# First version of a raw-semaphore recommender kernel: embedding gathers, two pairwise interaction layers with split-precision matmuls, and a three-layer top network

A Trainium2 kernel in raw Bass, reviewed for correctness before it was run.

## The reference

~~~python
import numpy as np
import jax
import jax.numpy as jnp
def _softmax(x, axis=-1):
    return jax.nn.softmax(x, axis=axis)
def _gelu(x):
    return jax.nn.gelu(x, approximate=True)
def _silu(x):
    return jax.nn.silu(x)
def _sigmoid(x):
    return jax.nn.sigmoid(x)
def _layernorm(x, axis=-1, eps=1e-05):
    m = jnp.mean(x, axis=axis, keepdims=True)
    v = jnp.var(x, axis=axis, keepdims=True)
    return (x - m) / jnp.sqrt(v + eps)
def _scatter_add(tgt, idx, src, axis=0):
    return tgt.at[idx].add(src)
def _segment_sum(src, seg, n):
    return jax.ops.segment_sum(src, seg, n)
kernel_name = 'mk_dlrm_tower_d1_rec_r8_d70751'
def setup_inputs(seed: int=0):
    np.random.seed(seed)
    _w = jnp.asarray
    def _rec_inputs():
        import jax
        import jax.numpy as jnp
        _tk = jax.random.key(seed)
        dense_ctx = jax.random.normal(jax.random.fold_in(_tk, 190), (1024, 16), jnp.float32)
        ids = jnp.stack([jax.random.randint(jax.random.fold_in(_tk, 200 + f), (1024,), 0, v, jnp.int32) for f, v in enumerate([1250, 12500, 125000, 1000, 125000, 1250, 125000, 1250, 125000, 1000, 125000, 1250, 125000, 125000, 1250, 1250, 125000, 1000, 125000, 1000, 12500, 1000, 1000, 125000, 1250, 125000, 125000, 12500, 1250, 1000, 1250, 125000, 125000, 1250, 1250, 1000, 12500, 12500, 1250])], axis=1)
        tbl_0 = 0.05 * jax.random.normal(jax.random.fold_in(_tk, 500 + 0), (1250, 16), jnp.float32)
        tbl_1 = 0.05 * jax.random.normal(jax.random.fold_in(_tk, 500 + 1), (12500, 16), jnp.float32)
        tbl_2 = 0.05 * jax.random.normal(jax.random.fold_in(_tk, 500 + 2), (125000, 16), jnp.float32)
        tbl_3 = 0.05 * jax.random.normal(jax.random.fold_in(_tk, 500 + 3), (1000, 16), jnp.float32)
        tbl_4 = 0.05 * jax.random.normal(jax.random.fold_in(_tk, 500 + 4), (125000, 16), jnp.float32)
        tbl_5 = 0.05 * jax.random.normal(jax.random.fold_in(_tk, 500 + 5), (1250, 16), jnp.float32)
        tbl_6 = 0.05 * jax.random.normal(jax.random.fold_in(_tk, 500 + 6), (125000, 16), jnp.float32)
        tbl_7 = 0.05 * jax.random.normal(jax.random.fold_in(_tk, 500 + 7), (1250, 16), jnp.float32)
        tbl_8 = 0.05 * jax.random.normal(jax.random.fold_in(_tk, 500 + 8), (125000, 16), jnp.float32)
        tbl_9 = 0.05 * jax.random.normal(jax.random.fold_in(_tk, 500 + 9), (1000, 16), jnp.float32)
        tbl_10 = 0.05 * jax.random.normal(jax.random.fold_in(_tk, 500 + 10), (125000, 16), jnp.float32)
        tbl_11 = 0.05 * jax.random.normal(jax.random.fold_in(_tk, 500 + 11), (1250, 16), jnp.float32)
        tbl_12 = 0.05 * jax.random.normal(jax.random.fold_in(_tk, 500 + 12), (125000, 16), jnp.float32)
        tbl_13 = 0.05 * jax.random.normal(jax.random.fold_in(_tk, 500 + 13), (125000, 16), jnp.float32)
        tbl_14 = 0.05 * jax.random.normal(jax.random.fold_in(_tk, 500 + 14), (1250, 16), jnp.float32)
        tbl_15 = 0.05 * jax.random.normal(jax.random.fold_in(_tk, 500 + 15), (1250, 16), jnp.float32)
        tbl_16 = 0.05 * jax.random.normal(jax.random.fold_in(_tk, 500 + 16), (125000, 16), jnp.float32)
        tbl_17 = 0.05 * jax.random.normal(jax.random.fold_in(_tk, 500 + 17), (1000, 16), jnp.float32)
        tbl_18 = 0.05 * jax.random.normal(jax.random.fold_in(_tk, 500 + 18), (125000, 16), jnp.float32)
        tbl_19 = 0.05 * jax.random.normal(jax.random.fold_in(_tk, 500 + 19), (1000, 16), jnp.float32)
        tbl_20 = 0.05 * jax.random.normal(jax.random.fold_in(_tk, 500 + 20), (12500, 16), jnp.float32)
        tbl_21 = 0.05 * jax.random.normal(jax.random.fold_in(_tk, 500 + 21), (1000, 16), jnp.float32)
        tbl_22 = 0.05 * jax.random.normal(jax.random.fold_in(_tk, 500 + 22), (1000, 16), jnp.float32)
        tbl_23 = 0.05 * jax.random.normal(jax.random.fold_in(_tk, 500 + 23), (125000, 16), jnp.float32)
        tbl_24 = 0.05 * jax.random.normal(jax.random.fold_in(_tk, 500 + 24), (1250, 16), jnp.float32)
        tbl_25 = 0.05 * jax.random.normal(jax.random.fold_in(_tk, 500 + 25), (125000, 16), jnp.float32)
        tbl_26 = 0.05 * jax.random.normal(jax.random.fold_in(_tk, 500 + 26), (125000, 16), jnp.float32)
        tbl_27 = 0.05 * jax.random.normal(jax.random.fold_in(_tk, 500 + 27), (12500, 16), jnp.float32)
        tbl_28 = 0.05 * jax.random.normal(jax.random.fold_in(_tk, 500 + 28), (1250, 16), jnp.float32)
        tbl_29 = 0.05 * jax.random.normal(jax.random.fold_in(_tk, 500 + 29), (1000, 16), jnp.float32)
        tbl_30 = 0.05 * jax.random.normal(jax.random.fold_in(_tk, 500 + 30), (1250, 16), jnp.float32)
        tbl_31 = 0.05 * jax.random.normal(jax.random.fold_in(_tk, 500 + 31), (125000, 16), jnp.float32)
        tbl_32 = 0.05 * jax.random.normal(jax.random.fold_in(_tk, 500 + 32), (125000, 16), jnp.float32)
        tbl_33 = 0.05 * jax.random.normal(jax.random.fold_in(_tk, 500 + 33), (1250, 16), jnp.float32)
        tbl_34 = 0.05 * jax.random.normal(jax.random.fold_in(_tk, 500 + 34), (1250, 16), jnp.float32)
        tbl_35 = 0.05 * jax.random.normal(jax.random.fold_in(_tk, 500 + 35), (1000, 16), jnp.float32)
        tbl_36 = 0.05 * jax.random.normal(jax.random.fold_in(_tk, 500 + 36), (12500, 16), jnp.float32)
        tbl_37 = 0.05 * jax.random.normal(jax.random.fold_in(_tk, 500 + 37), (12500, 16), jnp.float32)
        tbl_38 = 0.05 * jax.random.normal(jax.random.fold_in(_tk, 500 + 38), (1250, 16), jnp.float32)
        _rk = jax.random.fold_in(_tk, 7)
        W_top1 = 0.0693375 * jax.random.normal(jax.random.fold_in(_tk, 801), (208, 512), jnp.float32)
        W_top2 = 0.0441942 * jax.random.normal(jax.random.fold_in(_tk, 802), (512, 256), jnp.float32)
        W_top3 = 0.0625 * jax.random.normal(jax.random.fold_in(_tk, 803), (256, 1), jnp.float32)
        b_top1 = jnp.zeros((512,), jnp.float32)
        b_top2 = jnp.zeros((256,), jnp.float32)
        return (dense_ctx, ids, tbl_0, tbl_1, tbl_2, tbl_3, tbl_4, tbl_5, tbl_6, tbl_7, tbl_8, tbl_9, tbl_10, tbl_11, tbl_12, tbl_13, tbl_14, tbl_15, tbl_16, tbl_17, tbl_18, tbl_19, tbl_20, tbl_21, tbl_22, tbl_23, tbl_24, tbl_25, tbl_26, tbl_27, tbl_28, tbl_29, tbl_30, tbl_31, tbl_32, tbl_33, tbl_34, tbl_35, tbl_36, tbl_37, tbl_38, W_top1, b_top1, W_top2, b_top2, W_top3)
    dense_ctx, ids, tbl_0, tbl_1, tbl_2, tbl_3, tbl_4, tbl_5, tbl_6, tbl_7, tbl_8, tbl_9, tbl_10, tbl_11, tbl_12, tbl_13, tbl_14, tbl_15, tbl_16, tbl_17, tbl_18, tbl_19, tbl_20, tbl_21, tbl_22, tbl_23, tbl_24, tbl_25, tbl_26, tbl_27, tbl_28, tbl_29, tbl_30, tbl_31, tbl_32, tbl_33, tbl_34, tbl_35, tbl_36, tbl_37, tbl_38, W_top1, b_top1, W_top2, b_top2, W_top3 = _rec_inputs()
    def _L0_rec_setup():
        import jax, jax.numpy as jnp
        import numpy as np
        key = jax.random.key(seed)
        k1, k2, k3 = jax.random.split(key, 3)
        B, F0, D = (1024, 39, 16)
        L = 128
        hash_x = jax.random.normal(k1, (B, F0, D), dtype=jnp.float32)
        W0 = jax.random.normal(k2, (F0 * F0, L), dtype=jnp.float32) * 0.05
        W1 = jax.random.normal(k3, (F0 * (L // 2), L), dtype=jnp.float32) * 0.05
        return {'hash_x': hash_x, 'W0': W0, 'W1': W1}
    _L0_rec_all = _L0_rec_setup()
    _L0_rec_in = {k: v for k, v in _L0_rec_all.items() if k in ('W0', 'W1')}
    del _L0_rec_all
    return {'dense_ctx': dense_ctx, 'ids': ids, 'tbl_0': tbl_0, 'tbl_1': tbl_1, 'tbl_2': tbl_2, 'tbl_3': tbl_3, 'tbl_4': tbl_4, 'tbl_5': tbl_5, 'tbl_6': tbl_6, 'tbl_7': tbl_7, 'tbl_8': tbl_8, 'tbl_9': tbl_9, 'tbl_10': tbl_10, 'tbl_11': tbl_11, 'tbl_12': tbl_12, 'tbl_13': tbl_13, 'tbl_14': tbl_14, 'tbl_15': tbl_15, 'tbl_16': tbl_16, 'tbl_17': tbl_17, 'tbl_18': tbl_18, 'tbl_19': tbl_19, 'tbl_20': tbl_20, 'tbl_21': tbl_21, 'tbl_22': tbl_22, 'tbl_23': tbl_23, 'tbl_24': tbl_24, 'tbl_25': tbl_25, 'tbl_26': tbl_26, 'tbl_27': tbl_27, 'tbl_28': tbl_28, 'tbl_29': tbl_29, 'tbl_30': tbl_30, 'tbl_31': tbl_31, 'tbl_32': tbl_32, 'tbl_33': tbl_33, 'tbl_34': tbl_34, 'tbl_35': tbl_35, 'tbl_36': tbl_36, 'tbl_37': tbl_37, 'tbl_38': tbl_38, 'W_top1': W_top1, 'b_top1': b_top1, 'W_top2': W_top2, 'b_top2': b_top2, 'W_top3': W_top3, 'L0_rec_W0': _L0_rec_in['W0'], 'L0_rec_W1': _L0_rec_in['W1']}
def reference(dense_ctx, ids, tbl_0, tbl_1, tbl_2, tbl_3, tbl_4, tbl_5, tbl_6, tbl_7, tbl_8, tbl_9, tbl_10, tbl_11, tbl_12, tbl_13, tbl_14, tbl_15, tbl_16, tbl_17, tbl_18, tbl_19, tbl_20, tbl_21, tbl_22, tbl_23, tbl_24, tbl_25, tbl_26, tbl_27, tbl_28, tbl_29, tbl_30, tbl_31, tbl_32, tbl_33, tbl_34, tbl_35, tbl_36, tbl_37, tbl_38, W_top1, b_top1, W_top2, b_top2, W_top3, L0_rec_W0, L0_rec_W1):
    import jax
    import jax.numpy as jnp
    def _L0_rec_ref(hash_x, W0, W1):
        import jax, jax.numpy as jnp
        import numpy as np
        x0 = hash_x
        B, F0, D = x0.shape
        L = W0.shape[1]
        z0 = jnp.einsum('bid,bjd->bdij', x0, x0).reshape(B, D, F0 * F0)
        cur0 = jax.nn.relu(jnp.einsum('bdk,kl->bld', z0, W0))
        next_h, direct0 = jnp.split(cur0, 2, axis=1)
        Fk = next_h.shape[1]
        z1 = jnp.einsum('bid,bjd->bdij', x0, next_h).reshape(B, D, F0 * Fk)
        cur1 = jax.nn.relu(jnp.einsum('bdk,kl->bld', z1, W1))
        result = jnp.concatenate([direct0, cur1], axis=1)
        return jnp.sum(result, axis=-1)
    e = jnp.stack([tbl_0[ids[:, 0]], tbl_1[ids[:, 1]], tbl_2[ids[:, 2]], tbl_3[ids[:, 3]], tbl_4[ids[:, 4]], tbl_5[ids[:, 5]], tbl_6[ids[:, 6]], tbl_7[ids[:, 7]], tbl_8[ids[:, 8]], tbl_9[ids[:, 9]], tbl_10[ids[:, 10]], tbl_11[ids[:, 11]], tbl_12[ids[:, 12]], tbl_13[ids[:, 13]], tbl_14[ids[:, 14]], tbl_15[ids[:, 15]], tbl_16[ids[:, 16]], tbl_17[ids[:, 17]], tbl_18[ids[:, 18]], tbl_19[ids[:, 19]], tbl_20[ids[:, 20]], tbl_21[ids[:, 21]], tbl_22[ids[:, 22]], tbl_23[ids[:, 23]], tbl_24[ids[:, 24]], tbl_25[ids[:, 25]], tbl_26[ids[:, 26]], tbl_27[ids[:, 27]], tbl_28[ids[:, 28]], tbl_29[ids[:, 29]], tbl_30[ids[:, 30]], tbl_31[ids[:, 31]], tbl_32[ids[:, 32]], tbl_33[ids[:, 33]], tbl_34[ids[:, 34]], tbl_35[ids[:, 35]], tbl_36[ids[:, 36]], tbl_37[ids[:, 37]], tbl_38[ids[:, 38]]], axis=1)
    z = _L0_rec_ref(e, L0_rec_W0, L0_rec_W1)
    z = z.reshape(z.shape[0], -1)
    h = jnp.concatenate([z, dense_ctx], axis=1)
    h = jnp.maximum(h @ W_top1 + b_top1, 0.0)
    h = jnp.maximum(h @ W_top2 + b_top2, 0.0)
    y = h @ W_top3
    return y
_drawn_inputs = setup_inputs
def setup_inputs(seed=0):
    import zlib
    import numpy as np
    out = dict(_drawn_inputs(seed))
    spreads = {'b_top1': (0.0, 0.8), 'b_top2': (0.0, 0.449)}
    factors = {'tbl_0': 8.0,
     'tbl_1': 8.0,
     'tbl_2': 8.0,
     'tbl_3': 8.0,
     'tbl_4': 8.0,
     'tbl_5': 8.0,
     'tbl_6': 8.0,
     'tbl_7': 8.0,
     'tbl_8': 8.0,
     'tbl_9': 8.0,
     'tbl_10': 8.0,
     'tbl_11': 8.0,
     'tbl_12': 8.0,
     'tbl_13': 8.0,
     'tbl_14': 8.0,
     'tbl_15': 8.0,
     'tbl_16': 8.0,
     'tbl_17': 8.0,
     'tbl_18': 8.0,
     'tbl_19': 8.0,
     'tbl_20': 8.0,
     'tbl_21': 8.0,
     'tbl_22': 8.0,
     'tbl_23': 8.0,
     'tbl_24': 8.0,
     'tbl_25': 8.0,
     'tbl_26': 8.0,
     'tbl_27': 8.0,
     'tbl_28': 8.0,
     'tbl_29': 8.0,
     'tbl_30': 8.0,
     'tbl_31': 8.0,
     'tbl_32': 8.0,
     'tbl_33': 8.0,
     'tbl_34': 8.0,
     'tbl_35': 8.0,
     'tbl_36': 8.0,
     'tbl_37': 8.0,
     'tbl_38': 8.0,
     'L0_rec_W1': 8.0}
    for name, (base, spread) in spreads.items():
        noise = np.random.default_rng([zlib.crc32(name.encode()), seed]).standard_normal(out[name].shape)
        drawn = base * np.exp(spread * noise) if base else spread * noise
        out[name] = jnp.asarray(drawn.astype(out[name].dtype))
    for name, factor in factors.items():
        out[name] = (out[name] * factor).astype(out[name].dtype)
    return out
~~~

## The kernel

A first version; none has passed the check yet.

The kernel gathers 39 embedding rows per sample and splits them into three bf16 parts. It uses exact selection matmuls to replicate fields into PSUM, so that DVE can form the pairwise products of both interaction layers. Each product is split into a rounded float32r part and a remainder, and three matmuls accumulate near-fp32 results. One static event list drives PE, ACT, DVE and Pool: PE fills five events ahead, the subtractions are shared between DVE and Pool, and blocks 1 to 5 run in a hardware loop. The pooled features then go through the dense top network.

~~~python
from contextlib import ExitStack
import numpy as np
import concourse.bass as bass
from concourse import mybir
ALU = mybir.AluOpType
ACT = mybir.ActivationFunctionType
AX = mybir.AxisListType
F32 = mybir.dt.float32
F32R = mybir.dt.float32r
BF16 = mybir.dt.bfloat16
I32 = mybir.dt.int32
P = 128
BATCH, FIELDS, DIM, MAPS = 1024, 39, 16, 128
NEXT = MAPS // 2
DENSE, TOP1, TOP2 = 16, 512, 256
BLOCKS = BATCH // P
HALVES = 2
TILES = BLOCKS * HALVES
DT = DIM // HALVES
COLS = DT * P
BANK = 512
NB = COLS // BANK
SHIFTS = FIELDS // 2 + 1
REP = 3
ROWS0 = REP * FIELDS
CH0 = -(-SHIFTS // REP)
CH1 = -(-FIELDS // 2)
PARTS = 3
SELS = CH0 + CH1 + 1
SEL_COPY = CH0 + CH1
TILE_EVENTS = "11T11A11" + "01" * CH0 + "1" * (CH1 - 6 - CH0)
HEAD_EVENTS = "TA" + "0" * CH0
LOOK = 5
SUB_LAG = 2
NBUF = 6
RELU_LAG = LOOK
SUM_LAG = RELU_LAG + 2
POOL_SUBS = (13, 10)
GATHERS_ODD = 24
GATHER_SLOTS_ODD, GATHER_SLOTS_EVEN = 27, 18
SPLIT_AT = 21
def plan():
    events = []
    def add(kinds, tile):
        n = {"0": 0, "1": 0}
        for k in kinds:
            c = n.get(k, 0)
            if k in n:
                n[k] += 1
            events.append((k, tile if k == "1" else tile + 1, c))
    add(HEAD_EVENTS, -1)
    for t in range(TILES - 1):
        add(TILE_EVENTS, t)
    add("1" * CH1, TILES - 1)
    return events
def pairs():
    a = -np.ones((ROWS0, CH0), np.int64)
    b = -np.ones((ROWS0, CH0), np.int64)
    for s in range(SHIFTS):
        for f in range(FIELDS):
            g = (f + s) % FIELDS
            a[s % REP * FIELDS + f, s // REP] = f * FIELDS + g
            if s:
                b[s % REP * FIELDS + f, s // REP] = g * FIELDS + f
    return a, b
def selections():
    sel = np.zeros((PARTS, FIELDS, SELS, P), np.float32)
    for s in range(SHIFTS):
        for f in range(FIELDS):
            sel[:, (f + s) % FIELDS, s // REP, s % REP * FIELDS + f] = 1
    for f in range(FIELDS):
        sel[:, f, CH0 + f // 2, f % 2 * NEXT:f % 2 * NEXT + NEXT] = 1
        for r in range(REP):
            sel[:, f, SEL_COPY, r * FIELDS + f] = 1
    return sel.reshape(PARTS * FIELDS, SELS, P)
def build(nc, ids, tables, sel_in, w0a_in, w0b_in, w1_in, dense_in, top1_in, b1_in, top2_in, b2_in, top3_in, eye_in, out):
    events = plan()
    n_ev = len(events)
    head = len(HEAD_EVENTS)
    per_tile = len(TILE_EVENTS)
    per_block = HALVES * per_tile
    tile_at = [head + per_tile * t for t in range(TILES)]
    KR = PARTS * FIELDS
    steps_to, copies_to, dsubs_to, psubs_to = [], [], [], []
    on_pool = []
    n = [0, 0, 0, 0]
    for e, (kind, tile, c) in enumerate(events):
        step = kind in "01"
        at = (e - head) % per_tile
        par = (e - head) // per_tile % 2
        share = POOL_SUBS[par] if e >= head else CH0 - 3
        total = CH0 + CH1 if e >= head else CH0
        idx = sum(x in "01" for x in (TILE_EVENTS[:at] if e >= head else HEAD_EVENTS[:e]))
        if e >= tile_at[-1]:
            idx = e - tile_at[-1]
        pool = step and (idx * share) % total < share
        on_pool.append(pool)
        n[0] += step
        n[1] += not step
        n[2] += step and not pool
        n[3] += pool
        for k, to in enumerate((steps_to, copies_to, dsubs_to, psubs_to)):
            to.append(n[k])
    def per_block_of(to):
        return to[tile_at[4]] - to[tile_at[2]]
    B_EV, B_STEP, B_COPY = per_block, per_block_of(steps_to), per_block_of(copies_to)
    B_DSUB, B_PSUB = per_block_of(dsubs_to), per_block_of(psubs_to)
    last0 = {}
    last1 = {}
    for e, (kind, tile, c) in enumerate(events):
        if kind == "0":
            last0[tile] = e
        if kind == "1":
            last1[tile] = e
    first = {}
    for e, (kind, tile, c) in enumerate(events):
        first.setdefault((kind, tile), e)
    with ExitStack() as ctx:
        def sb(name, shape, dt=F32):
            return ctx.enter_context(nc.sbuf_tensor(name, shape, dt))
        def sem(name):
            return ctx.enter_context(nc.semaphore(name))
        ids_now = sb("ids_now", [P, FIELDS], I32)
        rows = sb("rows", [P, FIELDS * DIM])
        rest = sb("rest", [P, DIM, FIELDS])
        parts = sb("parts", [P, DIM, PARTS, FIELDS], BF16)
        xparts = sb("xparts", [KR, 2, COLS], BF16)
        work = sb("work", [P, SELS * P])
        xcopy = work[0:ROWS0, 0:COLS]
        hid = sb("hid", [P, 2, COLS])
        direct = work[:, COLS:2 * COLS]
        cur = work[:, 2 * COLS:3 * COLS]
        z = sb("z", [P, NBUF, COLS])
        zh = sb("zh", [P, NBUF, COLS], F32R)
        zl = sb("zl", [P, NBUF, COLS], F32R)
        wh = sb("wh", [P, CH0 + CH1, MAPS], F32R)
        wl = sb("wl", [P, CH0 + CH1, MAPS], F32R)
        sel = sb("sel", [KR, SELS, P], BF16)
        eye = sb("eye", [P, P], BF16)
        part_d = sb("part_d", [P, 2, P])
        part_c = sb("part_c", [P, 2, P])
        feat_c = sb("feat_c", [P, BATCH])
        feat_d = sb("feat_d", [P, BATCH])
        top1 = sb("top1", [P, 2, TOP1])
        top2 = sb("top2", [P, TOP1 // P, TOP2])
        top3 = sb("top3", [P, TOP2 // P])
        b1 = sb("b1", [P, TOP1 // P])
        b2 = sb("b2", [P, TOP2 // P])
        y_row = sb("y_row", [1, BATCH])
        stage_w1 = z[:, 0:3, :].rearrange("p a c -> p (a c)")[:, 0:CH1 * MAPS]
        stage_w0a = z[:, 3, 0:CH0 * MAPS]
        stage_w0b = z[:, 4, 0:CH0 * MAPS]
        stage_sel = work[0:KR, :]
        stage_eye = z[:, 5, 0:P]
        act1 = z[:, 0:TOP1 // P, :]
        act2 = z[:, TOP1 // P:TOP1 // P + TOP2 // P, :]
        psum = ctx.enter_context(nc.psum_tensor("psum", [P, 8, BANK], F32))
        slot = [psum[:, NB * s:NB * s + NB, :] for s in range(2)]
        acc = [psum[:, 4 + NB * s:4 + NB * s + NB, :] for s in range(2)]
        ids_loaded = sem("ids_loaded")
        w_loaded = sem("w_loaded")
        sel_loaded = sem("sel_loaded")
        top_loaded = sem("top_loaded")
        gathered = sem("gathered")
        split = sem("split")
        setup_v = sem("setup_v")
        w_ready = sem("w_ready")
        sel_ready = sem("sel_ready")
        filled = sem("filled")
        copied = sem("copied")
        multiplied = sem("multiplied")
        rounded = sem("rounded")
        low_v = sem("low_v")
        low_p = sem("low_p")
        summed = sem("summed")
        hid_ready = sem("hid_ready")
        direct_ready = sem("direct_ready")
        cur_ready = sem("cur_ready")
        direct_used = sem("direct_used")
        cur_used = sem("cur_used")
        feats = sem("feats")
        top1_mm = sem("top1_mm")
        top1_act = sem("top1_act")
        top2_mm = sem("top2_mm")
        top2_act = sem("top2_act")
        top3_mm = sem("top3_mm")
        y_ready = sem("y_ready")
        stored = sem("stored")
        block = ctx.enter_context(nc.Block())
        loop_from, loop_to = 1, BLOCKS - 2
        def timeline(engine, slots_of, before=None):
            for e in range(-LOOK, tile_at[2]):
                slots_of(e, 0)
            with engine.Fori(0, loop_to - loop_from) as i:
                for e in range(tile_at[2], tile_at[4]):
                    slots_of(e, i)
            for e in range(tile_at[2 * loop_to], n_ev + SUM_LAG + 4):
                slots_of(e, 0)
        def ev(e):
            return events[e] if 0 <= e < n_ev else (None, None, None)
        def block_of(e):
            t = -1 if e < head else min((e - head) // per_tile, TILES - 1)
            at = e if e < head else e - tile_at[t]
            return t % 2, at, (t - t % 2) // 2
        @block.sync
        def _(sp):
            def load_ids(b):
                sp.dma_start(ids_now[:], ids[b]).then_inc(ids_loaded, 16)
            load_ids(0)
            sp.dma_start(stage_sel, sel_in).then_inc(sel_loaded, 16)
            sp.dma_start(stage_eye, eye_in).then_inc(sel_loaded, 16)
            sp.dma_start(stage_w0a[0:ROWS0], w0a_in).then_inc(w_loaded, 16)
            sp.dma_start(stage_w0b[0:ROWS0], w0b_in).then_inc(w_loaded, 16)
            sp.dma_start(stage_w1, w1_in).then_inc(w_loaded, 16)
            sp.dma_start(top1[:], top1_in).then_inc(top_loaded, 16)
            sp.dma_start(top2[:], top2_in).then_inc(top_loaded, 16)
            sp.dma_start(top3[:], top3_in).then_inc(top_loaded, 16)
            sp.dma_start(b1[:], b1_in).then_inc(top_loaded, 16)
            sp.dma_start(b2[:], b2_in).then_inc(top_loaded, 16)
            sp.wait_ge(setup_v, 1)
            sp.dma_start(feat_d[0:DENSE, :], dense_in).then_inc(top_loaded, 16)
            with sp.Fori(1, BLOCKS) as b:
                sp.wait_ge(gathered, b * (16 * FIELDS))
                sp.dma_start(ids_now[:], ids[bass.ds(b, 1)].rearrange("a p f -> (a p) f")).then_inc(ids_loaded, 16)
            sp.wait_ge(y_ready, NB)
            sp.dma_start(out, y_row[:]).then_inc(stored, 16)
            sp.wait_ge(stored, 16)
        @block.gpsimd
        def _(pool):
            def gather(f):
                pool.indirect_dma_start(rows[:, f * DIM:(f + 1) * DIM], None, tables[f],
                                        bass.IndirectOffsetOnAxis(ap=ids_now[:, f:f + 1], axis=0)).then_inc(gathered, 16)
            def slots_of(e, i):
                odd, at, b = block_of(e)
                if e < 0:
                    return
                slots, lo, hi, blk = ((GATHER_SLOTS_ODD, 0, GATHERS_ODD, b + 2) if odd else
                                      (GATHER_SLOTS_EVEN, GATHERS_ODD, FIELDS, b + 1))
                if e < head:
                    slots = head
                if blk < BLOCKS and at < slots:
                    if odd and at == 0:
                        pool.wait_ge(ids_loaded, 16 * (blk + 1) + i * 16)
                        pool.wait_ge(split, 4 * blk - 3 + i * 4)
                        pool.wait_ge(split, 4 * blk - 2 + i * 4)
                    for f in range(lo + (hi - lo) * at // slots, lo + (hi - lo) * (at + 1) // slots):
                        gather(f)
                s = e - 1
                if 0 <= s < n_ev and on_pool[s]:
                    k = (steps_to[s] - 1) % NBUF
                    pool.wait_ge(rounded, steps_to[s] + i * B_STEP)
                    pool.tensor_tensor(zl[:, k, :], z[:, k, :], zh[:, k, :].bitcast(F32), ALU.subtract).then_inc(low_p, 1)
            pool.wait_ge(ids_loaded, 16)
            for f in range(FIELDS):
                gather(f)
            timeline(pool, slots_of)
        @block.vector
        def _(dve):
            rows_df = rows[:].rearrange("p (f d) -> p d f", d=DIM)
            def split_rows(n, b, i):
                if n == 0:
                    dve.wait_ge(gathered, 16 * FIELDS * (b + 1) + i * (16 * FIELDS))
                    if b > 0:
                        dve.wait_ge(filled, first["T", 2 * b - 1] + 1 + i * B_EV)
                else:
                    dve.wait_ge(split, 4 * b + n + i * 4)
                if n == 0:
                    ins = dve.tensor_copy(parts[:, :, 0, :], rows_df)
                elif n == 1:
                    ins = dve.tensor_tensor(rest[:], rows_df, parts[:, :, 0, :], ALU.subtract)
                elif n == 2:
                    ins = dve.tensor_copy(parts[:, :, 1, :], rest[:])
                else:
                    ins = dve.tensor_tensor(parts[:, :, 2, :], rest[:], parts[:, :, 1, :], ALU.subtract)
                ins.then_inc(split, 1)
            def multiply(e, i):
                kind, tile, c = events[e]
                k = (steps_to[e] - 1) % NBUF
                if steps_to[e] > NBUF:
                    o = max(x for x in range(e) if steps_to[x] == steps_to[e] - NBUF and events[x][0] in "01")
                    if on_pool[o]:
                        dve.wait_ge(low_p, psubs_to[o] + i * B_PSUB)
                    else:
                        dve.wait_ge(low_v, dsubs_to[o] + i * B_DSUB)
                if kind == "0":
                    if c == 0:
                        dve.wait_ge(copied, copies_to[first["A", tile]] + i * B_COPY)
                    dve.wait_ge(filled, e + 1 + i * B_EV)
                    src, other, to = slot[e % 2][0:ROWS0], xcopy, z[0:ROWS0, k, :]
                else:
                    if c == 0:
                        dve.wait_ge(hid_ready, tile + 1 + i * HALVES)
                    dve.wait_ge(filled, e + 1 + i * B_EV)
                    src, other, to = slot[e % 2], hid[:, tile % 2, :], z[:, k, :]
                dve.tensor_tensor(to, src.rearrange("p a b -> p (a b)"), other, ALU.mult).then_inc(multiplied, 1)
            def low(e, i):
                k = (steps_to[e] - 1) % NBUF
                r = ROWS0 if events[e][0] == "0" else P
                dve.wait_ge(rounded, steps_to[e] + i * B_STEP)
                dve.tensor_tensor(zl[0:r, k, :], z[0:r, k, :], zh[0:r, k, :].bitcast(F32), ALU.subtract).then_inc(low_v, 1)
            def sum_dims(src, part, feat, lo, tile, i, ready, used, n):
                dve.wait_ge(ready, tile + 1 + i * HALVES)
                if tile >= 2:
                    dve.wait_ge(feats, 2 * (tile // 2 - 1) + n + 1 + i * 2)
                dve.tensor_reduce(part[lo:P, tile % 2, :], src[lo:P, :].rearrange("p (d b) -> p b d", d=DT),
                                  AX.X, ALU.add).then_inc(used, 1)
                if tile % 2:
                    dve.wait_ge(used, tile + 1 + i * HALVES)
                    at = tile // 2 * P
                    to = feat[lo:P, at:at + P] if isinstance(i, int) else feat[lo:P, bass.ds(at + i * P, P)]
                    dve.tensor_tensor(to, part[lo:P, 0, :], part[lo:P, 1, :], ALU.add).then_inc(feats, 1)
            def slots_of(e, i):
                odd, at, b = block_of(e)
                if 0 <= e < n_ev and events[e][0] in "01":
                    multiply(e, i)
                s = e - SUB_LAG
                if 0 <= s < n_ev and events[s][0] in "01" and not on_pool[s]:
                    low(s, i)
                if e >= head and not odd and b + 1 < BLOCKS and SPLIT_AT <= at < SPLIT_AT + 4:
                    split_rows(at - SPLIT_AT, b + 1, i)
                for tile, last in last0.items():
                    if last + SUM_LAG == e:
                        sum_dims(direct, part_d, feat_d, NEXT, tile, i, direct_ready, direct_used, 0)
                for tile, last in last1.items():
                    if last + SUM_LAG == e:
                        sum_dims(cur, part_c, feat_c, 0, tile, i, cur_ready, cur_used, 1)
            dve.memset(feat_d[0:NEXT, :], 0.0).then_inc(setup_v, 1)
            split_rows(0, 0, 0)
            split_rows(1, 0, 0)
            split_rows(2, 0, 0)
            split_rows(3, 0, 0)
            dve.wait_ge(sel_loaded, 32)
            dve.tensor_copy(sel[:].rearrange("p s m -> p (s m)"), stage_sel)
            dve.tensor_copy(eye[:], stage_eye).then_inc(sel_ready, 1)
            dve.wait_ge(w_loaded, 48)
            w0h = wh[0:ROWS0, 0:CH0, :].rearrange("p c m -> p (c m)")
            w0l = wl[0:ROWS0, 0:CH0, :].rearrange("p c m -> p (c m)")
            w1h = wh[:, CH0:CH0 + CH1, :].rearrange("p c m -> p (c m)")
            w1l = wl[:, CH0:CH0 + CH1, :].rearrange("p c m -> p (c m)")
            dve.tensor_tensor(stage_w0a[0:ROWS0], stage_w0a[0:ROWS0], stage_w0b[0:ROWS0], ALU.add).then_inc(setup_v, 1)
            dve.wait_ge(setup_v, 2)
            dve.tensor_copy(w0h, stage_w0a[0:ROWS0])
            dve.tensor_copy(w1h, stage_w1).then_inc(setup_v, 1)
            dve.wait_ge(setup_v, 3)
            dve.tensor_tensor(w0l, stage_w0a[0:ROWS0], w0h.bitcast(F32), ALU.subtract)
            dve.tensor_tensor(w1l, stage_w1, w1h.bitcast(F32), ALU.subtract).then_inc(w_ready, 1)
            dve.wait_ge(w_ready, 1)
            timeline(dve, slots_of)
            dve.wait_ge(top3_mm, 1)
            for n in range(NB):
                dve.wait_ge(top3_mm, n + 1)
                dve.tensor_copy(y_row[:, n * BANK:(n + 1) * BANK], psum[0:1, 4 + n, :]).then_inc(y_ready, 1)
        @block.scalar
        def _(act):
            def copy_out(e, i):
                kind, tile, c = events[e]
                act.wait_ge(filled, e + 1 + i * B_EV)
                if kind == "T":
                    src = slot[e % 2][0:KR].rearrange("p a b -> p (a b)").bitcast(BF16)[:, 0:COLS]
                    act.copy(xparts[:, tile % 2, :], src).then_inc(copied, 1)
                else:
                    act.copy(xcopy, slot[e % 2][0:ROWS0].rearrange("p a b -> p (a b)")).then_inc(copied, 1)
            def round_high(e, i):
                k = (steps_to[e] - 1) % NBUF
                r = ROWS0 if events[e][0] == "0" else P
                act.wait_ge(multiplied, steps_to[e] + i * B_STEP)
                if steps_to[e] > NBUF:
                    act.wait_ge(summed, steps_to[e] - NBUF + i * B_STEP)
                act.copy(zh[0:r, k, :], z[0:r, k, :]).then_inc(rounded, 1)
            def relu0(tile, i):
                a = acc[tile % 2].rearrange("p a b -> p (a b)")
                act.wait_ge(summed, steps_to[last0[tile]] + i * B_STEP)
                if tile >= 1:
                    act.wait_ge(direct_used, tile + i * HALVES)
                act.activation(direct[NEXT:P, :], a[NEXT:P], ACT.Relu).then_inc(direct_ready, 1)
                act.activation(hid[0:NEXT, tile % 2, :], a[0:NEXT], ACT.Relu)
                act.activation(hid[NEXT:P, tile % 2, :], a[0:NEXT], ACT.Relu).then_inc(hid_ready, 1)
            def relu1(tile, i):
                act.wait_ge(summed, steps_to[last1[tile]] + i * B_STEP)
                if tile >= 1:
                    act.wait_ge(cur_used, tile + i * HALVES)
                act.activation(cur, acc[tile % 2].rearrange("p a b -> p (a b)"), ACT.Relu).then_inc(cur_ready, 1)
            def slots_of(e, i):
                if 0 <= e < n_ev:
                    if events[e][0] in "01":
                        round_high(e, i)
                    else:
                        copy_out(e, i)
                for tile, last in last0.items():
                    if last + RELU_LAG == e:
                        relu0(tile, i)
                for tile, last in last1.items():
                    if last + RELU_LAG == e:
                        relu1(tile, i)
            act.wait_ge(w_ready, 1)
            timeline(act, slots_of)
            act.wait_ge(top_loaded, 6 * 16)
            for n in range(NB):
                for m in range(TOP1 // P):
                    act.wait_ge(top1_mm, n * (TOP1 // P) + m + 1)
                    act.activation(act1[:, m, n * BANK:(n + 1) * BANK], psum[:, n * 4 + m, :], ACT.Relu,
                                   bias=b1[:, m:m + 1]).then_inc(top1_act, 1)
            for n in range(NB):
                for m in range(TOP2 // P):
                    act.wait_ge(top2_mm, n * (TOP2 // P) + m + 1)
                    act.activation(act2[:, m, n * BANK:(n + 1) * BANK], psum[:, n * 2 + m, :], ACT.Relu,
                                   bias=b2[:, m:m + 1]).then_inc(top2_act, 1)
        @block.tensor
        def _(pe):
            def fill(e, i):
                kind, tile, c = events[e]
                if e >= 2:
                    if events[e - 2][0] in "01":
                        pe.wait_ge(multiplied, steps_to[e - 2] + i * B_STEP)
                    else:
                        pe.wait_ge(copied, copies_to[e - 2] + i * B_COPY)
                to = slot[e % 2]
                if kind == "T":
                    pe.wait_ge(split, 4 * (tile // 2) + 4 + i * 4)
                    flat = to[0:KR].rearrange("p a b -> p (a b)").bitcast(BF16)
                    for d in range(DT):
                        src = parts[:, tile % 2 * DT + d, :, :].rearrange("p r f -> p (r f)")
                        ins = pe.transpose(flat[:, d * P:(d + 1) * P], src, eye[:])
                    ins.then_inc(filled, 1)
                    return
                if kind == "A":
                    pe.wait_ge(copied, copies_to[first["T", tile]] + i * B_COPY)
                m = P if kind == "1" else ROWS0
                s = {"0": c, "1": CH0 + c, "A": SEL_COPY}[kind]
                for n in range(NB):
                    ins = pe.matmul(to[0:m, n, :], sel[:, s, 0:m], xparts[:, tile % 2, n * BANK:(n + 1) * BANK],
                                    start=True, stop=True)
                ins.then_inc(filled, 1)
            def product(e, i):
                kind, tile, c = events[e]
                k = (steps_to[e] - 1) % NBUF
                r = ROWS0 if kind == "0" else P
                w = c if kind == "0" else CH0 + c
                chunks = CH0 if kind == "0" else CH1
                a = acc[tile % 2]
                if c == 0 and kind == "0" and tile >= 2:
                    pe.wait_ge(cur_ready, tile - 1 + i * HALVES)
                if c == 0 and kind == "1":
                    pe.wait_ge(hid_ready, tile + 1 + i * HALVES)
                pe.wait_ge(rounded, steps_to[e] + i * B_STEP)
                for j, (w_, z_) in enumerate(((wh, zh), (wl, zh), (wh, zl))):
                    if j == 2:
                        if on_pool[e]:
                            pe.wait_ge(low_p, psubs_to[e] + i * B_PSUB)
                        else:
                            pe.wait_ge(low_v, dsubs_to[e] + i * B_DSUB)
                    for n in range(NB):
                        ins = pe.matmul(a[:, n, :], w_[0:r, w, :], z_[0:r, k, n * BANK:(n + 1) * BANK],
                                        start=(c == 0 and j == 0), stop=(c == chunks - 1 and j == 2))
                ins.then_inc(summed, 1)
            def slots_of(e, i):
                if 0 <= e < n_ev and events[e][0] in "01":
                    product(e, i)
                if 0 <= e + LOOK < n_ev:
                    fill(e + LOOK, i)
            pe.wait_ge(sel_ready, 1)
            pe.wait_ge(w_ready, 1)
            timeline(pe, slots_of)
            pe.wait_ge(top_loaded, 6 * 16)
            pe.wait_ge(feats, 2 * BLOCKS)
            pe.wait_ge(cur_ready, TILES)
            pe.wait_ge(multiplied, steps_to[-1])
            for n in range(NB):
                for m in range(TOP1 // P):
                    for q, f in enumerate((feat_c, feat_d)):
                        ins = pe.matmul(psum[:, n * 4 + m, :], top1[:, q, m * P:(m + 1) * P],
                                        f[:, n * BANK:(n + 1) * BANK], start=(q == 0), stop=(q == 1))
                    ins.then_inc(top1_mm, 1)
            for n in range(NB):
                pe.wait_ge(top1_act, (n + 1) * (TOP1 // P))
                for m in range(TOP2 // P):
                    for q in range(TOP1 // P):
                        ins = pe.matmul(psum[:, n * 2 + m, :], top2[:, q, m * P:(m + 1) * P],
                                        act1[:, q, n * BANK:(n + 1) * BANK], start=(q == 0), stop=(q == TOP1 // P - 1))
                    ins.then_inc(top2_mm, 1)
            for n in range(NB):
                pe.wait_ge(top2_act, (n + 1) * (TOP2 // P))
                for q in range(TOP2 // P):
                    ins = pe.matmul(psum[0:1, 4 + n, :], top3[:, q:q + 1], act2[:, q, n * BANK:(n + 1) * BANK],
                                    start=(q == 0), stop=(q == TOP2 // P - 1))
                ins.then_inc(top3_mm, 1)
def kernel(**inputs):
    import concourse.bacc as bacc
    from concourse.bass_utils import run_bass_kernel_spmd
    nc = bacc.Bacc("TRN2", target_bir_lowering=False, num_devices=1)
    arrays = {}
    def given(name, a):
        a = np.ascontiguousarray(a)
        arrays[name] = a
        return nc.dram_tensor(name, a.shape, mybir.dt.from_np(a.dtype), kind="ExternalInput").ap()
    def rows_of(w, index):
        w = np.concatenate([w, np.zeros((1, w.shape[1]), w.dtype)])
        return w[index].reshape(index.shape[0], -1)
    w0 = np.asarray(inputs["L0_rec_W0"])
    w1 = np.asarray(inputs["L0_rec_W1"])
    a, b = pairs()
    w1_at = np.arange(CH1)[None, :] * P + np.arange(P)[:, None]
    w1_at[w1_at >= FIELDS * NEXT] = -1
    t1 = np.asarray(inputs["W_top1"])
    top1 = np.zeros((P, 2, TOP1), t1.dtype)
    top1[:, 0] = t1[NEXT:NEXT + MAPS]
    top1[NEXT:, 1] = t1[0:NEXT]
    top1[0:DENSE, 1] = t1[NEXT + MAPS:]
    args = [
        given("ids_dram", np.asarray(inputs["ids"]).reshape(BLOCKS, P, FIELDS)),
        [given(f"tbl_{f}_dram", np.asarray(inputs[f"tbl_{f}"])) for f in range(FIELDS)],
        given("sel_dram", selections().reshape(PARTS * FIELDS, SELS * P)),
        given("w0a_dram", rows_of(w0, a)),
        given("w0b_dram", rows_of(w0, b)),
        given("w1_dram", rows_of(w1, w1_at)),
        given("dense_dram", np.asarray(inputs["dense_ctx"]).T),
        given("top1_dram", top1),
        given("b1_dram", np.asarray(inputs["b_top1"]).reshape(-1, P).T),
        given("top2_dram", np.asarray(inputs["W_top2"]).reshape(-1, P, TOP2).transpose(1, 0, 2)),
        given("b2_dram", np.asarray(inputs["b_top2"]).reshape(-1, P).T),
        given("top3_dram", np.asarray(inputs["W_top3"]).reshape(-1, P).T),
        given("eye_dram", np.eye(P, dtype=np.float32)),
        nc.dram_tensor("y_dram", (1, BATCH), F32, kind="ExternalOutput").ap(),
    ]
    build(nc, *args)
    r = run_bass_kernel_spmd(nc, [arrays], core_ids=[0])
    return r.results[0]["y_dram"].reshape(BATCH, 1)
~~~

## The check

The check is the build for the chip, then a run in the instruction-level simulator with its race detector on. The run must end, and the outputs must be finite and agree with the reference within bounds. The ways it can end:

A. it passes
B. a data race: two accesses to the same memory (SBUF, PSUM or DRAM) that nothing orders, a PSUM bank conflict among them
C. a semaphore race: a wait that different increments can meet, or an increment or clear that is not ordered with a wait and can change what the wait sees
D. deadlock or hang: instructions wait on each other for ever, whether the build finds the cycle, the simulator stops, or the run times out
E. NaN or inf turns up in an output or on the way
F. wrong values: finite, but they differ from the reference by more than the check allows
G. a read of memory that was never written or still holds another tile's data, or an access out of bounds
H. the build refuses the kernel: no space, an operand or instruction that the hardware rules do not allow, or a check of the builder such as low-precision accumulation
I. the chip stops the program with an error

## The review, before the run

**Event plan.** `HEAD_EVENTS` has 9 events: T, A and seven "0" at e=2..8. A tile has 29 events, and 9+29·15+20 gives 464. A block has 58 events (even, so `e % 2` repeats) and 54 steps (a multiple of `NBUF`), so the loop body's slot and buffer numbers repeat correctly.

**Head-to-tile-0 transition (least trust).** In steady state, eight "1" events separate the last "0" of a tile from that tile's first "1". In the head there are none: `last0[0]` is 8, and e=9 is the first "1" of tile 0.
- DVE: `multiply(9)` has c=0 and does `dve.wait_ge(hid_ready, 1)` before it can raise `multiplied` to 8.
- ACT: `relu0(0)`, the first increment of `hid_ready`, is emitted at `last + RELU_LAG == e`, which is slot 13. At slot 9 the same in-order stream runs `round_high(9)`, which waits for `multiplied >= 8`. ACT waits for DVE, and DVE waits for an ACT instruction four slots later.
- PE closes a second cycle. Slot 6 issues `fill(6 + LOOK)`, which is `fill(11)`, and that waits for `multiplied >= steps_to[9] = 8`. `relu0(0)` needs `summed >= 7`, which comes from `product(8)` in PE slot 8, behind that fill.

No other instruction raises `multiplied` or `hid_ready`. Both cycles are independent of timing.

**Earlier progress.** `fill(0)` needs `split >= 4`, which the DVE prologue gives. `fill(1)` needs `copied >= 1`. `multiply(2)` needs `copied >= 2` and `filled >= 3`. Pool's wait for `ids_loaded >= 32` is met once block 0's 39 gathers reach 624. Nothing stops before e=9.

**Second suspicion: Pool subtraction.** DVE's `low` limits itself to `0:r`. Pool uses `zl[:, k, :], z[:, k, :], zh[:, k, :]` on all 128 partitions. Head step e=2 is on Pool, and only `zh[0:117, 0, :]` has been written. In the simulator, rows 117..127 of `zh` are NaN, and NaN goes into `zl[117:128]` if the read is let through. `product` reads only `z_[0:r]`, and later "1" steps rewrite all rows, so no output would carry it. A simulator that halts on such a read or result would stop here, before the deadlock.

**Checked and found safe.**
- Gather and split: `rows` is overwritten only after `split` reaches the second reader. `ids_now` is reloaded only after all gathers of the block. The increments of `gathered` and `ids_loaded` are exact.
- z/zh/zl reuse: `multiply` waits for the low part six steps back. `round_high` waits for `summed` six steps back, which also protects `zl`.
- Accumulators: both chains of a tile use `acc[tile % 2]`, separated by `hid_ready`. Tile t+2 waits for `cur_ready >= t+1`. `start` is set once per chain and bank, so the clearing of written-bits per bank, which the Trainium skill's PSUM page describes, hits no open group.
- Fill slots: each refill waits for the consumer two events back.
- `hid`, `xcopy`, `xparts` and `parts` are ordered through `summed` or `filled`.
- Staging in `z` and `work` is consumed before `w_ready`, which gates ACT and PE.
- Transposes: 8·128 bf16 is 2 KiB, one bank. Output dtype equals input dtype.
- SBUF: about 167 KB per partition. PSUM: all eight banks. No operand shape looks illegal, and ACT may shift partitions 0..63 to 64..127.
- Indices: shifts 0..19 over 39 fields cover each unordered pair once. The padding entries of `w0` and `w1` select the zero row. `top1`'s row order matches direct, cur, dense.
- Numerics: three bf16 parts restore x, and the three-term float32r product drops only the low·low term.

The strongest finding is the circular wait at event 9. What could come before it is a build refusal, or a halt on the NaN rows in Pool's first subtraction.

A 2%, B 3%, C 2%, D 66%, E 9%, F 1%, G 10%, H 6%, I 1%

Forecast: D

## The result

The version read memory that it had not written, or went out of bounds.

~~~text
RuntimeError: Attempt to read data for sbuf tensor zh (id: 14) accessed memory that's partially uninitialized
~~~

## The repair

A later version passed the same check. Against the failing version:

~~~diff
--- before.py
+++ after.py
@@ -29,8 +29,8 @@
 SELS = CH0 + CH1 + 1
 SEL_COPY = CH0 + CH1
 TILE_EVENTS = "11T11A11" + "01" * CH0 + "1" * (CH1 - 6 - CH0)
-HEAD_EVENTS = "TA" + "0" * CH0
 LOOK = 5
+HEAD_EVENTS = "TA" + "0" * CH0 + "-" * (LOOK + 1)
 SUB_LAG = 2
 NBUF = 6
 RELU_LAG = LOOK
@@ -81,9 +81,9 @@
     per_block = HALVES * per_tile
     tile_at = [head + per_tile * t for t in range(TILES)]
     KR = PARTS * FIELDS
-    steps_to, copies_to, dsubs_to, psubs_to = [], [], [], []
+    steps_to, copies_to, dsubs_to, psubs_to, fills_to = [], [], [], [], []
     on_pool = []
-    n = [0, 0, 0, 0]
+    n = [0, 0, 0, 0, 0]
     for e, (kind, tile, c) in enumerate(events):
         step = kind in "01"
         at = (e - head) % per_tile
@@ -96,14 +96,15 @@
         pool = step and (idx * share) % total < share
         on_pool.append(pool)
         n[0] += step
-        n[1] += not step
+        n[1] += kind in "TA"
         n[2] += step and not pool
         n[3] += pool
-        for k, to in enumerate((steps_to, copies_to, dsubs_to, psubs_to)):
+        n[4] += kind != "-"
+        for k, to in enumerate((steps_to, copies_to, dsubs_to, psubs_to, fills_to)):
             to.append(n[k])
     def per_block_of(to):
         return to[tile_at[4]] - to[tile_at[2]]
-    B_EV, B_STEP, B_COPY = per_block, per_block_of(steps_to), per_block_of(copies_to)
+    B_FILL, B_STEP, B_COPY = per_block_of(fills_to), per_block_of(steps_to), per_block_of(copies_to)
     B_DSUB, B_PSUB = per_block_of(dsubs_to), per_block_of(psubs_to)
     last0 = {}
     last1 = {}
@@ -236,20 +237,23 @@
                     return
                 slots, lo, hi, blk = ((GATHER_SLOTS_ODD, 0, GATHERS_ODD, b + 2) if odd else
                                       (GATHER_SLOTS_EVEN, GATHERS_ODD, FIELDS, b + 1))
+                start = 1
                 if e < head:
-                    slots = head
-                if blk < BLOCKS and at < slots:
-                    if odd and at == 0:
-                        pool.wait_ge(ids_loaded, 16 * (blk + 1) + i * 16)
-                        pool.wait_ge(split, 4 * blk - 3 + i * 4)
-                        pool.wait_ge(split, 4 * blk - 2 + i * 4)
-                    for f in range(lo + (hi - lo) * at // slots, lo + (hi - lo) * (at + 1) // slots):
-                        gather(f)
+                    slots, start = head - 1, 0
+                if odd and at == start and blk < BLOCKS:
+                    pool.wait_ge(ids_loaded, 16 * (blk + 1) + i * 16)
+                    pool.wait_ge(split, 4 * blk - 2 + i * 4)
                 s = e - 1
                 if 0 <= s < n_ev and on_pool[s]:
                     k = (steps_to[s] - 1) % NBUF
+                    r = ROWS0 if events[s][0] == "0" else P
                     pool.wait_ge(rounded, steps_to[s] + i * B_STEP)
-                    pool.tensor_tensor(zl[:, k, :], z[:, k, :], zh[:, k, :].bitcast(F32), ALU.subtract).then_inc(low_p, 1)
+                    pool.tensor_tensor(zl[0:r, k, :], z[0:r, k, :], zh[0:r, k, :].bitcast(F32),
+                                       ALU.subtract).then_inc(low_p, 1)
+                if blk < BLOCKS and start <= at < start + slots:
+                    n = at - start
+                    for f in range(lo + (hi - lo) * n // slots, lo + (hi - lo) * (n + 1) // slots):
+                        gather(f)
             pool.wait_ge(ids_loaded, 16)
             for f in range(FIELDS):
                 gather(f)
@@ -261,7 +265,7 @@
                 if n == 0:
                     dve.wait_ge(gathered, 16 * FIELDS * (b + 1) + i * (16 * FIELDS))
                     if b > 0:
-                        dve.wait_ge(filled, first["T", 2 * b - 1] + 1 + i * B_EV)
+                        dve.wait_ge(filled, fills_to[first["T", 2 * b - 1]] + i * B_FILL)
                 else:
                     dve.wait_ge(split, 4 * b + n + i * 4)
                 if n == 0:
@@ -285,12 +289,12 @@
                 if kind == "0":
                     if c == 0:
                         dve.wait_ge(copied, copies_to[first["A", tile]] + i * B_COPY)
-                    dve.wait_ge(filled, e + 1 + i * B_EV)
+                    dve.wait_ge(filled, fills_to[e] + i * B_FILL)
                     src, other, to = slot[e % 2][0:ROWS0], xcopy, z[0:ROWS0, k, :]
                 else:
                     if c == 0:
                         dve.wait_ge(hid_ready, tile + 1 + i * HALVES)
-                    dve.wait_ge(filled, e + 1 + i * B_EV)
+                    dve.wait_ge(filled, fills_to[e] + i * B_FILL)
                     src, other, to = slot[e % 2], hid[:, tile % 2, :], z[:, k, :]
                 dve.tensor_tensor(to, src.rearrange("p a b -> p (a b)"), other, ALU.mult).then_inc(multiplied, 1)
             def low(e, i):
@@ -354,7 +358,7 @@
         def _(act):
             def copy_out(e, i):
                 kind, tile, c = events[e]
-                act.wait_ge(filled, e + 1 + i * B_EV)
+                act.wait_ge(filled, fills_to[e] + i * B_FILL)
                 if kind == "T":
                     src = slot[e % 2][0:KR].rearrange("p a b -> p (a b)").bitcast(BF16)[:, 0:COLS]
                     act.copy(xparts[:, tile % 2, :], src).then_inc(copied, 1)
@@ -384,7 +388,7 @@
                 if 0 <= e < n_ev:
                     if events[e][0] in "01":
                         round_high(e, i)
-                    else:
+                    elif events[e][0] in "TA":
                         copy_out(e, i)
                 for tile, last in last0.items():
                     if last + RELU_LAG == e:
@@ -409,11 +413,11 @@
         def _(pe):
             def fill(e, i):
                 kind, tile, c = events[e]
-                if e >= 2:
-                    if events[e - 2][0] in "01":
-                        pe.wait_ge(multiplied, steps_to[e - 2] + i * B_STEP)
-                    else:
-                        pe.wait_ge(copied, copies_to[e - 2] + i * B_COPY)
+                uses = [x for x in range(e % 2, e, 2) if events[x][0] != "-"]
+                if uses and events[uses[-1]][0] in "01":
+                    pe.wait_ge(multiplied, steps_to[uses[-1]] + i * B_STEP)
+                elif uses:
+                    pe.wait_ge(copied, copies_to[uses[-1]] + i * B_COPY)
                 to = slot[e % 2]
                 if kind == "T":
                     pe.wait_ge(split, 4 * (tile // 2) + 4 + i * 4)
@@ -456,7 +460,7 @@
             def slots_of(e, i):
                 if 0 <= e < n_ev and events[e][0] in "01":
                     product(e, i)
-                if 0 <= e + LOOK < n_ev:
+                if 0 <= e + LOOK < n_ev and events[e + LOOK][0] != "-":
                     fill(e + LOOK, i)
             pe.wait_ge(sel_ready, 1)
             pe.wait_ge(w_ready, 1)
~~~

## Which parts matter

Each of these was run through the same check:

- only the part of the repair at lines 239 to 252 (from `if e < head:`) of the failing version: deadlocked ("DeadlockException: Deadlock detected! / simulate(): machine quiescent with 6 timeline(s) still parked — deadlock: /   core 0 I-2184: parked on SemWait { wait: SyncWait { sync_type: semaphore, id: 111, ant_name: Some("multiplied"), wait_mode: sem_ge_imm, wait_value: Some(8), wait_reg: None }, receive_overhead_ns: 4 }")
- only the part of the repair at lines 387 to 459 (from `else:`) of the failing version: read memory that it had not written, or went out of bounds, as before
- the repair without its part at lines 239 to 252 (from `if e < head:`) of the failing version: read memory that it had not written, or went out of bounds, as before

## Why

**The fault.** Pool's half of the subtraction ignores the row count of the step:

`pool.tensor_tensor(zl[:, k, :], z[:, k, :], zh[:, k, :].bitcast(F32), ALU.subtract).then_inc(low_p, 1)`

It reads 128 partitions of `zh`. A "0" step has only `ROWS0` = 3·39 = 117 rows. ACT writes exactly those: `r = ROWS0 if events[e][0] == "0" else P`, then `act.copy(zh[0:r, k, :], z[0:r, k, :])`. That copy is the only writer of `zh`. DVE's `low` carries the same `r`; Pool's version does not.

**How the message comes about.**
- `CH0` is 7, so in the head `share` is 4 and `total` is 7. The first step, e=2, has `idx` 0, and 0 < 4 puts it on Pool, with `k` = 0.
- Pool's wait `rounded >= 1` is met once ACT has written `zh[0:117, 0, :]`.
- Pool then reads rows 117..127 of `zh` slot 0, which nothing has written. No "1" step has run yet.
- The tool names `zh` and not `z` because `stage_w1` covers `z` slots 0 to 2 up to column 2560. Slot 0 of `z` was therefore filled on all 128 rows by the weight load.

**The cure.** The hunk from `if e < head:` adds `r = ROWS0 if events[s][0] == "0" else P` and slices all three operands with `0:r`. The runs decide that this hunk holds the cure. The repair without it fails as before, and the hunk alone gets past the read. It is a real cure: Pool now touches the rows the step defines, as DVE does, and `product` reads only `z_[0:r]`.

The same hunk also moves the gathers behind the subtraction and drops the wait on `4 * blk - 3`, which the wait on the larger value implies. No run separates these from the row limit. By the code they have nothing to do with rows 117..127.

**A second fault stood behind it.** With that hunk alone the run deadlocks on `multiplied`, value 8. `steps_to[9]` is 8, so the first "1" of tile 0 never gets multiplied.
- DVE slot 9 begins with `multiply(9)`, which waits for `hid_ready >= 1`. Behind it in the same slot stands `low(7)`, since e=3, 5 and 7 belong to DVE.
- ACT slot 9 holds `round_high(9)`, waiting for `multiplied >= 8`. `relu0(0)`, which raises `hid_ready`, stands behind it in slot 13.
- PE slot 6 holds `fill(11)`, waiting for the same value. `product(8)`, which `relu0(0)` needs through `summed >= 7`, stands behind it in slot 8.

The six "-" events move tile 0's first "1" to e=15. Then `relu0(0)` in slot 13 precedes `round_high(15)`, and `product(8)` in slot 8 precedes `fill(17)` in slot 12, the first fill that waits for that multiply. `low(7)` also runs before `multiply(15)`. `fills_to`, `B_FILL`, `kind in "TA"`, the `elif`, the `uses` list and the skipped fills keep counts and slot reuse right when some events do nothing. None of these lines touches the uninitialised read.

**Not settled.** The parked instruction is either `round_high(9)` or `fill(11)`; the message does not say which. Whether the gather reorder is needed, and whether fewer than six "-" events would do, was not run.

## On a chip

By the code, the read itself would not spoil the result on a chip: whatever bytes lay in rows 117..127 of `zh` would go into `zl` rows that `product` skips for "0" steps and that a "1" step rewrites before reading. The circular wait behind it does not depend on timing and would hang a chip as well; the Trainium skill's page "Debugging Trainium Hangs" lists unsatisfiable semaphore waits as a cause of hangs.

## The review in hindsight

The review named the cause but chose another letter. Its second suspicion has the instruction, the event e=2 and the rows 117..127, and even says: "A simulator that halts on such a read or result would stop here, before the deadlock."

The step that went wrong is the weighing: "The strongest finding is the circular wait at event 9." It had the order right, naming the halt as something that could come before the deadlock, but it gave the halt little weight, although the check lists a read of memory that was never written as an ending of its own, G. Pool's read belongs to event 2, and `product(2)` and `multiply(8)` both wait for the `low_p` increment of that same subtraction, so the read runs before anything can park on event 9.

It also followed the NaN downstream and took comfort that "no output would carry it". That matters for values, not for a check on the read itself. "Nothing stops before e=9" holds for the semaphore waits it had traced; as a statement about the whole run it contradicts the second suspicion.

The deadlock finding was sound, and the run of the partial repair confirms it with the predicted value 8. It left out one arm of the cycle: `low(7)` sits behind `multiply(9)` in DVE slot 9.

## What to carry to other kernels

When the same operation is shared between two engines, compare the operand slices of both copies for every step kind; where a row limit is present in one and absent in the other, ask whether the extra rows were ever written, even if no consumer reads the result. Check each read against the writes that precede it, tensor by tensor, because staging may have filled one operand and not its neighbour. When two faults are found, order them by when they execute, and expect the second to appear once the first is mended.
